# A change to a kernel

A Trainium2 kernel in raw Bass. Each change is traced through the code before it is run; then its result is given, and at the end why.

## The inputs

From the reference program:

~~~python
kernel_name = 'mk_seq_preln_d1_jaxref_r8_d2c7a4'
_drawn_inputs = setup_inputs
def setup_inputs(seed: int=0):
    np.random.seed(seed)
    _w = jnp.asarray
    def _L0_attn_setup():
        import jax, jax.numpy as jnp
        import numpy as np
        key = jax.random.key(seed)
        kx, kt = jax.random.split(key)
        b, n, d = (4, 512, 128)
        x = jax.random.normal(kx, (b, n, d), dtype=jnp.float32)
        t = jax.random.normal(kt, (n, d), dtype=jnp.float32)
        return {'x': x, 't': t}
    _L0_attn_in = _L0_attn_setup()
    def _L0_ffn_setup():
        import jax, jax.numpy as jnp
        import numpy as np
        D = 128
        N_EXP = 8
        TOP_K = 1
        key = jax.random.key(seed)
        ks = jax.random.split(key, 7)
        s = 0.02
        return {'x': jax.random.normal(ks[0], (4, 256, D), jnp.float32), 'gate_w': jax.random.normal(ks[1], (D, N_EXP), jnp.float32) * s, 'gate_b': jnp.zeros((N_EXP,), jnp.float32), 'w1': jax.random.normal(ks[2], (N_EXP, D, 4 * D), jnp.float32) * s, 'b1': jnp.zeros((N_EXP, 4 * D), jnp.float32), 'w2': jax.random.normal(ks[3], (N_EXP, 4 * D, D), jnp.float32) * s, 'b2': jnp.zeros((N_EXP, D), jnp.float32)}
    _L0_ffn_in = _L0_ffn_setup()
    _d = {'L0_attn_x': _L0_attn_in['x'], 'L0_attn_t': _L0_attn_in['t'], 'L0_ffn_gate_w': _L0_ffn_in['gate_w'], 'L0_ffn_gate_b': _L0_ffn_in['gate_b'], 'L0_ffn_w1': _L0_ffn_in['w1'], 'L0_ffn_b1': _L0_ffn_in['b1'], 'L0_ffn_w2': _L0_ffn_in['w2'], 'L0_ffn_b2': _L0_ffn_in['b2']}
    _x0 = _d['L0_attn_x']
    _d['L0_attn_x'] = jax.random.normal(jax.random.fold_in(jax.random.key(seed), 1), (4, 512, 128), dtype=_x0.dtype)
    del _x0
    return _d
def setup_inputs(seed=0):
    import zlib
    import numpy as np
    out = dict(_drawn_inputs(seed))
    spreads = {'L0_ffn_gate_b': (0.0, 0.8), 'L0_ffn_b1': (0.0, 0.8), 'L0_ffn_b2': (0.0, 2.0)}
    factors = {'L0_ffn_gate_w': 8.0, 'L0_ffn_w1': 8.0, 'L0_ffn_w2': 8.0}
    for name, (base, spread) in spreads.items():
        noise = np.random.default_rng([zlib.crc32(name.encode()), seed]).standard_normal(out[name].shape)
        drawn = base * np.exp(spread * noise) if base else spread * noise
        out[name] = jnp.asarray(drawn.astype(out[name].dtype))
    for name, factor in factors.items():
        out[name] = (out[name] * factor).astype(out[name].dtype)
    return out
~~~

## The kernel

This version passes the check below. Parts that the changes do not touch are left out, as marked.

~~~python
from contextlib import ExitStack
import concourse.bass as bass
from concourse import mybir
P = 128
ALU = mybir.AluOpType
ACT = mybir.ActivationFunctionType
F32 = mybir.dt.float32
I32 = mybir.dt.int32
U32 = mybir.dt.uint32
AX_X = mybir.AxisListType.X
B, N, D = 4, 512, 128
BLK = 2
S = N // BLK // P
KT = N // 2 // P
G = BLK * B * S
NE = 8
FF = 512
C = FF // P
EPS = 1e-5
ROW = D + 4
RSTD, MR, WGT, TOK = D, D + 1, D + 2, D + 3
HG = G // BLK
CH = BLK * S
REGION = 2 * B * N
BLANK = NE * REGION - P
FIXED = NE
MOVING = (HG * P + (HG - 1) * P + NE * (P - 1)) // P
TILES = FIXED + MOVING
CORE = FIXED + HG + NE - 2
NOB = 8
NW = 8
AHEAD = 3
NX = 4
WARM = 9
ON_ACT = (1, 4, 4, 4)
M_ID, M_RANK, M_ALT, M_PICK, M_CARRY = 0, P, 2 * P, 2 * P + 2, 2 * P + 2 + NE * B
M_IOTA = M_CARRY + NE * (B + 1)
M_REG = M_IOTA + 1
M_SEED = M_REG + NE
M_FIRST = M_SEED + NE
M_COLS = M_FIRST + NE
def build(nc, x, taps, gate_w, gate_b, w1, b1, w2, b2, fwd, inv, misc, tok, out):
    with ExitStack() as ctx:
        def sb(name, shape, dt=F32):
            return ctx.enter_context(nc.sbuf_tensor(name, shape, dt))
        def sem(name):
            return ctx.enter_context(nc.semaphore(name))
# ... lines 48 to 53 left out
        ones_sb = sb("ones_sb", [P, P])
# ... lines 55 to 72 left out
        rows = sb("rows", [P, G, ROW])
        xT = sb("xT", [P, G, P])
        lg, df, ex, sc, pos = (sb(n, [P, CH, NE, B]) for n in ("lg", "df", "ex", "sc", "pos"))
        oh = sb("oh", [P, CH, NE, 1 + B])
        cum = sb("cum", [P, CH, NE, 1 + B])
        red = sb("red", [P, CH, 4, B])
        seed1 = sb("seed1", [P, NE])
        cnti = sb("cnti", [P, 2, NE], I32)
        ends = sb("ends", [P, 2, NE])
        cmp = sb("cmp", [P, 5, NE])
        ecnt = sb("ecnt", [P, 3])
        over = sb("over", [P, 1])
        overs = sb("overs", [P, MOVING])
        mask = sb("mask", [P, MOVING], I32)
        idx = sb("idx", [P, MOVING], U32)
        eidx = sb("eidx", [P, 1], I32)
        usedi = sb("usedi", [P, 1], I32)
        tfirst = sb("tfirst", [P, 1], I32)
        slot = sb("slot", [P, G], U32)
        blank = sb("blank", [P, ROW])
        xs = sb("xs", [P, TILES, ROW])
        xsn = sb("xsn", [P, NX, D])
        xsT = sb("xsT", [P, NX, P])
        wst = sb("wst", [P, NW, C, P])
        hT = sb("hT", [P, 2, C, P])
        yb = sb("yb", [P, NOB, D])
        ob = sb("ob", [P, NOB, D])
        warm = sb("warm", [P, 2])
        ps = ctx.enter_context(nc.psum_tensor("ps", [P, 8, 512], F32))
        scratch = nc.dram_tensor("scratch", [NE * REGION, ROW], F32)
# ... lines 103 to 107 left out
        dve_step, ones_set, half_set, blank_set = (sem(n) for n in ("dve_step", "ones_set", "half_set", "blank_set"))
# ... lines 109 to 112 left out
        x_spec = sem("x_spec")
        x0k0, x0k1, x1k0, x1k0_sum = sem("x0k0"), sem("x0k1"), sem("x1k0"), sem("x1k0_sum")
        y0_spec = [sem(f"y0_spec{kt}") for kt in range(KT)]
        y1a_spec = [sem(f"y1a_spec{kt}") for kt in range(KT)]
        y1b_spec = [sem(f"y1b_spec{kt}") for kt in range(KT)]
        y_conv, x1_done, bn_done = sem("y_conv"), sem("x1_done"), sem("bn_done")
        tok_set = sem("tok_set")
        xt_psum, xt_done, logits = sem("xt_psum"), sem("xt_done"), sem("logits")
        df_done, ex_done, oh_done, cum_done, ranked = (sem(n) for n in ("df_done", "ex_done", "oh_done", "cum_done", "ranked"))
        seeded, blanks_out, overs_done, mask_psum = (sem(n) for n in ("seeded", "blanks_out", "overs_done", "mask_psum"))
        tfirst_done, eidx_done, slot_done = sem("tfirst_done"), sem("eidx_done"), sem("slot_done")
        rows_out = [sem(f"rows_out{i}") for i in range(BLK)]
        xs_in = [sem(f"xs_in{n}") for n in range(TILES)]
        xsn_done, xsT_psum, xsT_done = sem("xsn_done"), sem("xsT_psum"), sem("xsT_done")
        wst_in = [sem(f"wst_in{n}") for n in range(NW)]
        h_psum, h_done = sem("h_psum"), sem("h_done")
        y_psum, yb_done, o_done = sem("y_psum"), sem("yb_done"), sem("o_done")
        o_out = [sem(f"o_out{n}") for n in range(NOB)]
        xng = xn.rearrange("p k s b d -> p (k s b) d")
        ident = misc_sb[:, M_ID:M_ID + P]
# ... lines 133 to 136 left out
        iota = misc_sb[:, M_IOTA:M_REG]
        region = misc_sb[:, M_REG:M_SEED]
        seed = misc_sb[:, M_SEED:M_FIRST]
        tile_row = misc_sb[:, M_FIRST:M_COLS]
        bank = [6, 7, 2, 3]
        lg_ps = [ps[:, bank[c], 0:NE * B] for c in range(CH)]
        rank_ps = [ps[:, bank[c], NE * B:2 * NE * B] for c in range(CH)]
        mask_ps = ps[:, bank[CH - 1], 3 * NE * B:3 * NE * B + MOVING]
        tot_ps = [ps[:, bank[c], 2 * NE * B:2 * NE * B + NE] for c in range(CH)]
        def x_group(g):
            k, s, b = g // HG, g // B % S, g % B
            return x_sb[:, k, b, s, :]
        def load_groups(n):
            return [n // 2 * HG + s * B + n % 2 * 2 + b for s in range(S) for b in range(2)]
        def x_normalized(eng, n):
            eng.wait_ge(xn_act, sum(ON_ACT[:n]))
            eng.wait_ge(xn_dve, sum(4 - a for a in ON_ACT[:n]))
        def halves(a, k, h):
            return a.rearrange("p (k s h b) -> p k h s b", k=BLK, s=S, h=2)[:, k, h]
        def flat(a):
            return a.rearrange("p e g -> p (e g)")
        def by_group(a):
            return a.rearrange("p e g -> p g e")
        def all_e(a):
            return a.unsqueeze(1).to_broadcast([P, NE, B])
        def one(e):
            return slice(e, e + 1) if type(e) is int else bass.ds(e, 1)
        def expert_of(eng, t):
            if t < FIXED:
                return t
            return eng.value_load(eidx[t - FIXED:t - FIXED + 1, 0:1], min_val=0, max_val=NE - 1)
        def tiles_used(eng):
            eng.wait_ge(eidx_done, 1)
            return eng.value_load(usedi[0:1, 0:1], min_val=0, max_val=MOVING)
        def all_tiles(eng, tiles):
            tiles(0, FIXED)
            used = tiles_used(eng)
            tiles(FIXED, CORE)
            with eng.If(used > CORE - FIXED):
                tiles(CORE, TILES)
        block = ctx.enter_context(nc.Block())
        @block.sync
        def _(sp):
            xv = x.rearrange("b (k p s) d -> k p b (s d)", k=BLK, s=S)
            def load_x(k, h):
                sp.dma_start(x_sb[:, k, 2 * h:2 * h + 2].rearrange("p b s d -> p b (s d)"),
                             xv[k, :, 2 * h:2 * h + 2, :]).then_inc(x_in[k][h], 16)
            def load_fwd(kt):
                n = S * 2 * P
                sp.dma_start(fwd_sb[:, kt].rearrange("p b c d -> p (b c d)"), fwd[:, kt * n:(kt + 1) * n]
                             ).then_inc(fwd_in[kt], 16)
# ... lines 188 to 192 left out
            load_x(1, 1)
            sp.dma_start(inv_sb.rearrange("p a b c d -> p (a b c d)"), inv).then_inc(inv_in, 16)
            sp.wait_ge(blank_set, 2)
            sp.dma_start(scratch.ap().rearrange("(e r) c -> r e c", e=NE)[0:P],
                         blank[:].unsqueeze(1).to_broadcast([P, NE, ROW])).then_inc(blanks_out, 16)
            sp.dma_start(b2_sb.rearrange("p e d -> p (e d)"),
                         b2.rearrange("e d -> (e d)").partition_broadcast(P)).then_inc(b2_in, 16)
            for u in range(FIXED):
                sp.dma_start(wst[:, u].rearrange("p c q -> p (c q)"), w1[u]).then_inc(wst_in[u], 16)
            sp.dma_start(w2_sb.rearrange("p e c d -> p (e c) d"),
                         w2.rearrange("e (c p) d -> p (e c) d", c=C)).then_inc(w2_in, 16)
            sp.wait_ge(rows_out[0], 16 * HG)
            for u in range(FIXED):
                sp.dma_start(xs[:, u, :], scratch[u * REGION:u * REGION + P, :]).then_inc(xs_in[u], 16)
            def first_row(u):
                return sp.value_load(tfirst[u - FIXED:u - FIXED + 1, 0:1], min_val=0, max_val=BLANK)
            def load_rows(u, r):
                sp.dma_start(xs[:, u, :], scratch[bass.ds(r, P), :]).then_inc(xs_in[u], 16)
            def load_w1(u, r):
                sp.wait_ge(h_psum, u - NW + 1)
                sp.dma_start(wst[:, u % NW].rearrange("p c q -> p (c q)"),
                             w1[bass.ds(r // REGION, 1)].rearrange("e d f -> d (e f)")).then_inc(wst_in[u % NW], 16)
            def load_tile(u):
                r = first_row(u)
                load_rows(u, r)
                load_w1(u, r)
            def stores_done(end):
                for n in range(NOB):
                    sp.wait_ge(o_out[n], 16 * len(range(n, end, NOB)))
            sp.wait_ge(tfirst_done, 1)
            r = {}
            for u in range(FIXED, FIXED + AHEAD):
                r[u] = first_row(u)
                load_w1(u, r[u])
            sp.wait_ge(rows_out[1], 16 * HG)
            for u in range(FIXED, FIXED + AHEAD):
                load_rows(u, r[u])
            for u in range(FIXED + AHEAD, CORE):
                load_tile(u)
            used = tiles_used(sp)
            stores_done(CORE)
            with sp.If(used > CORE - FIXED):
                for u in range(CORE, TILES):
                    load_tile(u)
                stores_done(TILES)
        @block.scalar
        def _(act):
            act.dma_start(t_sb.rearrange("p k s d -> p k (s d)"),
# ... lines 241 to 248 left out
            def normalize_x(n):
                act.wait_ge(nmr_done, n + 1)
                for g in load_groups(n)[:ON_ACT[n]]:
                    nc.scalar.activation(xng[:, g, :], x_group(g), ACT.Identity, bias=nmr[:, g:g + 1],
                                         scale=rstd[:, g:g + 1]).then_inc(xn_act, 1)
            def taps_out(kt):
                act.wait_ge(t_spec, kt + 1)
                nc.scalar.activation(ts[:, kt, :, ::2, :], ps[:, 6 + kt, :].rearrange("p (k r d) -> p k r d", k=BLK, r=2),
                                     ACT.Copy).then_inc(t_copied, 1)
# ... lines 258 to 270 left out
            def transposed(c):
                act.wait_ge(xt_psum, c + 1)
                nc.scalar.activation(xT[:, B * c:B * c + B, :].rearrange("p g d -> p (g d)"),
                                     ps[:, bank[c], :], ACT.Copy).then_inc(xt_done, 1)
            def gate_exp(c):
                act.wait_ge(df_done, c + 1)
                nc.scalar.activation(flat(ex[:, c]), flat(df[:, c]), ACT.Exp).then_inc(ex_done, 1)
# ... lines 278 to 285 left out
            nc.scalar.activation(warm[:, 0:1], half[:, 0:1], ACT.Gelu)
            def tiles(first, end):
                for t in range(first, end):
                    par = t % 2
                    e = expert_of(act, t)
                    act.wait_ge(h_psum, t + 1)
                    if t >= 2:
                        act.wait_ge(y_psum, t - 1)
                    for c in range(C):
                        nc.scalar.activation(hT[:, par, c, :], ps[:, 4 + par, c * P:(c + 1) * P], ACT.Gelu,
                                             bias=b1_sb[:, one(e), c]).then_inc(h_done, 1)
            all_tiles(act, tiles)
        @block.gpsimd
        def _(pool):
            nc.gpsimd.memset(ones_sb[:], 1.0).then_inc(ones_set, 1)
            nc.gpsimd.memset(half[:], -0.5).then_inc(half_set, 1)
            nc.gpsimd.memset(blank[:, 0:TOK], 0.0).then_inc(blank_set, 1)
            nc.gpsimd.memset(blank.bitcast(I32)[:, TOK:TOK + 1], B * N).then_inc(blank_set, 1)
            pool.wait_ge(half_set, 1)
            def inv_sqrt(n, r, v, w, m, mr):
                pool.wait_ge(var_done, n + 1)
                nc.gpsimd.tensor_tensor(r, v, w, ALU.pow).then_inc(rstd_done, 1)
                pool.wait_ge(rstd_done, n + 1)
                nc.gpsimd.tensor_tensor(mr, m, r, ALU.mult).then_inc(nmr_done, 1)
            for n in range(2 * BLK):
                inv_sqrt(n, *(halves(a, n // 2, n % 2) for a in (rstd, var, half, nmr, nmr)))
            pool.wait_ge(t_copied, KT)
            pool.wait_ge(alt_done, 2)
            nc.gpsimd.tensor_tensor(k1[:, :, 0, :], ts[:, :, 1, 0, :], t_alt[:, :, 1, :], ALU.subtract).then_inc(k1_done, 1)
            nc.gpsimd.tensor_tensor(k1[:, :, 1, :], t_alt[:, :, 2, :], ts[:, :, 1, 2, :], ALU.subtract).then_inc(k1_done, 1)
            nc.gpsimd.tensor_tensor(k1[:, :, 2, :], t_alt[:, :, 0, :], ts[:, :, 1, 2, :], ALU.add).then_inc(k1_done, 1)
            pool.wait_ge(tok_in, 16)
            nc.gpsimd.tensor_copy(rows.bitcast(I32)[:, :, TOK], tok_sb[:]).then_inc(tok_set, 1)
            def add_parts(kt, term, done):
                nc.gpsimd.tensor_tensor(pr[:, kt, term, 0], pr[:, kt, term, 0], pr[:, kt, term, 1], ALU.add
                                        ).then_inc(done, 1)
# ... lines 322 to 327 left out
            def inv_sqrt_x1(c):
                g0, g1 = B * c, B * c + B
                inv_sqrt(2 * BLK + c, rows[:, g0:g1, RSTD], var[:, g0:g1], half[:, g0:g1],
                         mv[:, g0:g1, 0], rows[:, g0:g1, MR])
            def scatter(c):
                pool.wait_ge(slot_done, c + 1)
                for g in range(B * c, B * c + B):
                    nc.gpsimd.indirect_dma_start(
                        out=scratch.ap(), out_offset=bass.IndirectOffsetOnAxis(ap=slot[:, g:g + 1], axis=0),
                        in_=rows[:, g, :], in_offset=None).then_inc(rows_out[c // S], 16)
            inv_sqrt_x1(0)
            pool.wait_ge(x1k0, 1)
# ... lines 340 to 347 left out
            inv_sqrt_x1(3)
            pool.wait_ge(nmr_done, 2 * BLK + CH)
            scatter(2)
            scatter(3)
            def tiles(first, end):
                for t in range(first, end):
                    to = xs.bitcast(U32)[:, t, TOK:TOK + 1] if t < FIXED else idx[:, t - FIXED:t - FIXED + 1]
                    pool.wait_ge(o_done, t + 1)
                    nc.gpsimd.indirect_dma_start(
                        out=out, out_offset=bass.IndirectOffsetOnAxis(ap=to, axis=0),
                        in_=ob[:, t % NOB, :], in_offset=None, bounds_check=B * N - 1, oob_is_err=False
                    ).then_inc(o_out[t % NOB], 16)
            all_tiles(pool, tiles)
        @block.vector
        def _(dve):
            done = [0]
            def link(ins):
                done[0] += 1
                ins.then_inc(dve_step, 1)
                dve.wait_ge(dve_step, done[0])
            def bn(groups, src):
                for g in groups:
                    last = nc.vector.bn_stats(st[:, g, :], src(g))
                return last
            def aggregate(groups, part):
                for g in groups:
                    last = nc.vector.bn_aggr(mv[:, g, :], st[:, g, :])
                link(last)
                return nc.vector.tensor_scalar(part(var), part(mv[:, :, 1]), EPS, None, ALU.add)
            def stats_x(n):
                def part(a):
                    return halves(a, n // 2, n % 2)
                dve.wait_ge(x_in[n // 2][n % 2], 16)
                link(bn(load_groups(n), x_group))
                aggregate(load_groups(n), part)
                nc.vector.tensor_scalar(part(nmr), part(mv[:, :, 0]), -1.0, None, ALU.mult).then_inc(var_done, 1)
            def normalize_x(n):
                dve.wait_ge(rstd_done, n + 1)
                for g in load_groups(n)[ON_ACT[n]:]:
                    nc.vector.tensor_scalar(xng[:, g, :], x_group(g), mv[:, g, 0:1], rstd[:, g:g + 1],
                                            ALU.subtract, ALU.mult).then_inc(xn_dve, 1)
            stats_x(0)
            dve.wait_ge(misc_in, 16)
            nc.vector.tensor_copy(oh[:, 0, :, 0], seed).then_inc(seeded, 1)
            nc.vector.tensor_scalar(seed1[:], seed, 1.0, None, ALU.add)
            normalize_x(0)
            stats_x(1)
            stats_x(2)
            stats_x(3)
            def times_re(kt, term, spec, taps_k, b0, b1):
                spec = spec.rearrange("p r (b d) -> p r b d", d=D)
                to = pr[:, kt, term, 0, :, b0 * D:b1 * D].rearrange("p r (b d) -> p r b d", d=D)
                re = taps_k[:, 0, :].unsqueeze(1).unsqueeze(1).to_broadcast([P, 2, b1 - b0, D])
                return nc.vector.tensor_tensor(to, spec, re, ALU.mult)
            def times_im(kt, term, spec, taps_k, b0, b1):
                spec = spec.rearrange("p r (b d) -> p r b d", d=D)
                to = pr[:, kt, term, 1, :, b0 * D:b1 * D].rearrange("p r (b d) -> p r b d", d=D)
                im = taps_k[:, 1:3, :].unsqueeze(2).to_broadcast([P, 2, b1 - b0, D])
                return nc.vector.tensor_tensor(to, spec[:, ::-1], im, ALU.mult)
            def x0_times(kt, h, term, taps_k):
                spec = ps[:, 2 * h + kt, :].rearrange("p (r n) -> p r n", r=2)
                times_re(kt, term, spec, taps_k, 2 * h, 2 * h + 2)
                return times_im(kt, term, spec, taps_k, 2 * h, 2 * h + 2)
            def x1_times_re(kt):
                dve.wait_ge(x_spec, 8 + 2 * kt + 2)
                return times_re(kt, 2, ps[:, 4 * (1 - kt):4 * (1 - kt) + 2, :], ts[:, kt, 0], 0, B)
            def x1_times_im(kt):
                return times_im(kt, 2, ps[:, 4 * (1 - kt):4 * (1 - kt) + 2, :], ts[:, kt, 0], 0, B)
            def add_parts(kt):
                return nc.vector.tensor_tensor(pr[:, kt, 2, 0], pr[:, kt, 2, 0], pr[:, kt, 2, 1], ALU.add)
# ... lines 418 to 424 left out
            dve.wait_ge(gw_psum, 1)
            nc.vector.scalar_tensor_tensor(gwc[:], ps[:, 7, 0:NE], -1.0 / D, gw_sb[:], ALU.mult, ALU.add).then_inc(gwc_done, 1)
            dve.wait_ge(k1_done, 3)
            for kt in range(KT):
                for h in range(2):
                    x0_times(kt, h, 1, k1[:, kt]).then_inc(x0k1, 1)
            def sum_x1(c):
                k, s = c // S, c % S
                dve.wait_ge(y_conv, c + 1)
                nc.vector.tensor_tensor(rows[:, B * c:B * c + B, 0:D], x_sb[:, k, :, s, :],
                                        ps[:, bank[c], :].rearrange("p (b d) -> p b d", d=D), ALU.add).then_inc(x1_done, 1)
                dve.wait_ge(x1_done, c + 1)
                return bn(range(B * c, B * c + B), lambda g: rows[:, g, 0:D])
            def stats_x1(c):
                aggregate(range(B * c, B * c + B), lambda a: a[:, B * c:B * c + B]).then_inc(var_done, 1)
            def make_x1(c):
                link(sum_x1(c))
                stats_x1(c)
            def choose(c):
                lg_v = lg_ps[c].rearrange("p (e g) -> p e g", g=B)
                dve.wait_ge(rstd_done, 2 * BLK + c + 1)
                dve.wait_ge(logits, c + 1)
                link(nc.vector.tensor_tensor(lg[:, c], lg_v, all_e(rows[:, B * c:B * c + B, RSTD]), ALU.mult))
                link(nc.vector.tensor_tensor(lg[:, c], lg[:, c], gb_sb[:].unsqueeze(2).to_broadcast([P, NE, B]), ALU.add))
                link(nc.vector.tensor_reduce(red[:, c, 0], by_group(lg[:, c]), AX_X, ALU.max))
                nc.vector.tensor_tensor(df[:, c], lg[:, c], all_e(red[:, c, 0]), ALU.subtract).then_inc(df_done, 1)
                dve.wait_ge(df_done, c + 1)
                link(nc.vector.scalar_tensor_tensor(flat(sc[:, c]), flat(df[:, c]), 0.0, pick, ALU.is_ge, ALU.mult))
                link(nc.vector.tensor_reduce(red[:, c, 1], by_group(sc[:, c]), AX_X, ALU.max))
                nc.vector.tensor_tensor(oh[:, c, :, 1:], sc[:, c], all_e(red[:, c, 1]), ALU.is_equal).then_inc(oh_done, 1)
                dve.wait_ge(oh_done, c + 1)
                dve.wait_ge(seeded, c + 1)
                nc.vector.tensor_tensor_scan(flat(cum[:, c]), carry, flat(oh[:, c]), 0.0, ALU.mult, ALU.add).then_inc(cum_done, 1)
                if c % S == 0:
                    dve.wait_ge(cum_done, c + 1)
                    nc.vector.tensor_copy(oh[:, c + 1, :, 0], cum[:, c, :, B]).then_inc(seeded, 1)
            def weigh(c):
                dve.wait_ge(ex_done, c + 1)
                link(nc.vector.tensor_reduce(red[:, c, 2], by_group(ex[:, c]), AX_X, ALU.add))
                nc.vector.reciprocal(rows[:, B * c:B * c + B, WGT], red[:, c, 2])
            def place(c):
                dve.wait_ge(ranked, c + 1)
                link(nc.vector.tensor_tensor(pos[:, c], rank_ps[c].rearrange("p (e g) -> p e g", g=B), oh[:, c, :, 1:], ALU.mult))
                link(nc.vector.tensor_reduce(red[:, c, 3], by_group(pos[:, c]), AX_X, ALU.add))
                nc.vector.tensor_copy(slot[:, B * c:B * c + B], red[:, c, 3]).then_inc(slot_done, 1)
            def restart():
                nc.vector.scalar_tensor_tensor(oh[:, S, :, 0], tot_ps[S - 1], 1.0 / P, seed1[:], ALU.mult, ALU.max).then_inc(seeded, 1)
            def plan():
                tot = tot_ps[CH - 1]
                end, start = ends[:, 0], ends[:, 1]
                link(nc.vector.scalar_tensor_tensor(cnti[:, 0], tot, -1.0, region, ALU.add, ALU.subtract))
                link(nc.vector.tensor_scalar(cnti[:, 1], cnti[:, 0], 7, None, ALU.logical_shift_right))
                link(nc.vector.tensor_tensor_scan(end, ones_sb[:, 0:NE], cnti[:, 1], 0.0, ALU.mult, ALU.add))
                nc.vector.tensor_scalar(cmp[:, 0], end, iota, None, ALU.is_le)
                link(nc.vector.tensor_tensor(start, end, cnti[:, 1], ALU.subtract))
                nc.vector.tensor_reduce(ecnt[:, 0:1], cmp[:, 0], AX_X, ALU.add)
                nc.vector.scalar_tensor_tensor(cmp[:, 1], start, iota, cmp[:, 0], ALU.is_le, ALU.subtract)
                link(nc.vector.scalar_tensor_tensor(cmp[:, 2], start, float(-P), tile_row, ALU.mult, ALU.add))
                nc.vector.scalar_tensor_tensor(cmp[:, 4], tot, float(-P), cmp[:, 1], ALU.add, ALU.mult)
                link(nc.vector.scalar_tensor_tensor(cmp[:, 3], cmp[:, 2], float(P), cmp[:, 1], ALU.add, ALU.mult))
                nc.vector.tensor_reduce(ecnt[:, 2:3], cmp[:, 4], AX_X, ALU.add)
                link(nc.vector.tensor_reduce(ecnt[:, 1:2], cmp[:, 3], AX_X, ALU.add))
                nc.vector.scalar_tensor_tensor(tfirst[:], ecnt[:, 1:2], float(BLANK), ecnt[:, 2:3], ALU.add, ALU.min).then_inc(tfirst_done, 1)
                nc.vector.tensor_copy(usedi[0:1, :], end[0:1, NE - 1:NE])
                nc.vector.tensor_scalar(eidx[:], ecnt[:, 0:1], float(NE - 1), None, ALU.min).then_inc(eidx_done, 1)
                dve.wait_ge(tfirst_done, 1)
                link(nc.vector.scalar_tensor_tensor(over[:], ecnt[:, 1:2], float(BLANK), tfirst[:], ALU.add, ALU.subtract))
                nc.vector.tensor_scalar(overs[:], ident[:, 0:MOVING], over[:], None, ALU.mult).then_inc(overs_done, 1)
            def mask_rows():
                dve.wait_ge(mask_psum, 1)
                link(nc.vector.tensor_scalar(mask[:], mask_ps, iota, float(B * N), ALU.is_gt, ALU.mult))
            def finish(t):
                par = t % NOB
                e = expert_of(dve, t)
                w = xs[:, t, WGT:WGT + 1]
                nc.vector.scalar_tensor_tensor(yb[:, par, :].unsqueeze(1), b2_sb[:, one(e), :], w,
                                               xs[:, t, 0:D].unsqueeze(1), ALU.mult, ALU.add).then_inc(yb_done, 1)
                if t >= NOB:
                    dve.wait_ge(o_out[par], 16 * (t // NOB))
                dve.wait_ge(yb_done, t + 1)
                dve.wait_ge(y_psum, t + 1)
                nc.vector.scalar_tensor_tensor(ob[:, par, :], ps[:, 6 + t % 2, 0:D], w, yb[:, par, :],
                                               ALU.mult, ALU.add).then_inc(o_done, 1)
            def normalize_rows(u):
                dve.wait_ge(xs_in[u], 16)
                if u >= NX:
                    dve.wait_ge(xsT_psum, u - NX + 1)
                nc.vector.tensor_scalar(xsn[:, u % NX, :], xs[:, u, 0:D], xs[:, u, RSTD:RSTD + 1], xs[:, u, MR:MR + 1],
                                        ALU.mult, ALU.subtract).then_inc(xsn_done, 1)
                if u >= FIXED:
                    n = u - FIXED
                    nc.vector.tensor_tensor(idx[:, n:n + 1], xs.bitcast(I32)[:, u, TOK:TOK + 1], mask[:, n:n + 1], ALU.add)
            def transposed(u):
                dve.wait_ge(xsT_psum, u + 1)
                if u >= NX:
                    dve.wait_ge(h_psum, u - NX + 1)
                nc.vector.tensor_copy(xsT[:, u % NX, :], ps[:, u % 2, 0:P]).then_inc(xsT_done, 1)
            def into(first, end):
                normalize_rows(first)
                normalize_rows(first + 1)
                transposed(first)
                if first + 2 < end:
                    normalize_rows(first + 2)
                transposed(first + 1)
            def onward(first, end, end_of_all):
                for t in range(first, end):
                    if t + 3 < end_of_all:
                        normalize_rows(t + 3)
                    if t + 2 < end_of_all:
                        transposed(t + 2)
                    if t >= 1 and t != CORE:
                        finish(t - 1)
                    if t == 0:
                        place(3)
                    elif t == 1:
                        plan()
                    elif t == 3:
                        mask_rows()
            def tiles():
                dve.wait_ge(b2_in, 16)
                normalize_rows(0)
                normalize_rows(1)
                transposed(0)
                place(2)
                transposed(1)
                normalize_rows(2)
                choose(3)
                weigh(3)
                onward(0, FIXED - 3, CORE)
                transposed(FIXED - 1)
                finish(FIXED - 4)
                finish(FIXED - 3)
                normalize_rows(FIXED)
                transposed(FIXED)
                finish(FIXED - 2)
                normalize_rows(FIXED + 1)
                normalize_rows(FIXED + 2)
                transposed(FIXED + 1)
                used = tiles_used(dve)
                onward(FIXED, CORE, CORE)
                finish(CORE - 1)
                with dve.If(used > CORE - FIXED):
                    into(CORE, TILES)
                    onward(CORE, TILES, TILES)
                    finish(TILES - 1)
            x1_times_re(0)
            make_x1(0)
            x1_times_im(0).then_inc(x1k0, 1)
# ... lines 573 to 579 left out
            dve.wait_ge(x1k0_sum, 1)
            nc.vector.tensor_tensor(pr[:, 0, 2, 0], pr[:, 0, 2, 0], pr[:, 0, 1, 0], ALU.add).then_inc(y1b_spec[0], 1)
            x1_times_re(1)
            place(1)
            link(x1_times_im(1))
            add_parts(1).then_inc(y1b_spec[1], 1)
            restart()
            make_x1(2)
            make_x1(3)
            choose(2)
            weigh(2)
            tiles()
        @block.tensor
        def _(pe):
            def transform(dst, kt, ri, rhs):
                for s in range(S):
                    last = nc.tensor.matmul(dst, fwd_sb[:, kt, s, ri, :], rhs[s], start=(s == 0), stop=(s == S - 1))
                return last
# ... lines 598 to 614 left out
            def x1_spectrum(kt, ri):
                transform(ps[:, 4 * (1 - kt) + ri, :], kt, ri, [xn[:, 1, s, :, :] for s in range(S)]).then_inc(x_spec, 1)
# ... lines 617 to 621 left out
            pe.wait_ge(gate_in, 32)
            nc.tensor.matmul(ps[:, 7, 0:NE], ones_sb[:], gw_sb[:], start=True, stop=True).then_inc(gw_psum, 1)
            x_normalized(pe, 4)
            for ri in range(2):
                x1_spectrum(0, ri)
            def inverse(c, kt, term, first, last_one):
                for ri in range(2):
                    last = nc.tensor.matmul(ps[:, bank[c], :], inv_sb[:, kt, ri, c % S, :], pr[:, kt, term, 0, ri, :],
                                            start=first and ri == 0, stop=last_one and ri == 1)
                if last_one:
                    last.then_inc(y_conv, 1)
            def transposes(c):
                pe.wait_ge(x1_done, c + 1)
                for b in range(B):
                    last = nc.tensor.transpose(ps[:, bank[c], b * P:(b + 1) * P], rows[:, B * c + b, 0:D], ident)
                last.then_inc(xt_psum, 1)
            def gate_logits(c):
                lg_v = lg_ps[c].rearrange("p (e g) -> p g e", g=B)
                pe.wait_ge(gwc_done, 1)
                pe.wait_ge(xt_done, c + 1)
                for b in range(B):
                    last = nc.tensor.matmul(lg_v[:, b, :], xT[:, B * c + b, :], gwc[:], start=True, stop=True)
                last.then_inc(logits, 1)
            def keep_warm(n):
                for _ in range(n):
                    nc.tensor.matmul(ps[:, 1, 0:P], ones_sb[:], ones_sb[:], start=True, stop=True)
# ... lines 648 to 691 left out
            def transpose_rows(u):
                pe.wait_ge(xsn_done, u + 1)
                if u >= 2:
                    pe.wait_ge(xsT_done, u - 1)
                nc.tensor.transpose(ps[:, u % 2, 0:P], xsn[:, u % NX, :], ident).then_inc(xsT_psum, 1)
            def hidden(u):
                pe.wait_ge(xsT_done, u + 1)
                pe.wait_ge(wst_in[u % NW], 16 * (u // NW + 1))
                if u >= 2:
                    pe.wait_ge(h_done, C * (u - 1))
                for c in range(C):
                    last = nc.tensor.matmul(ps[:, 4 + u % 2, c * P:(c + 1) * P], wst[:, u % NW, c, :], xsT[:, u % NX, :],
                                            start=True, stop=True)
                last.then_inc(h_psum, 1)
            def project(t):
                e = expert_of(pe, t)
                if t >= 2:
                    pe.wait_ge(o_done, t - 1)
                for c in range(C):
                    pe.wait_ge(h_done, C * t + c + 1)
                    last = nc.tensor.matmul(ps[:, 6 + t % 2, 0:D], hT[:, t % 2, c, :], w2_sb[:, one(e), c, :],
                                            start=(c == 0), stop=(c == C - 1))
                last.then_inc(y_psum, 1)
            def into(first):
                transpose_rows(first)
                transpose_rows(first + 1)
                hidden(first)
            def onward(first, end, end_of_all):
                for t in range(first, end):
                    if t + 2 < end_of_all:
                        transpose_rows(t + 2)
                    if t + 1 < end_of_all:
                        hidden(t + 1)
                    if t == 0:
                        ranks(3)
                    project(t)
                    if t == 2:
                        pe.wait_ge(overs_done, 1)
                        nc.tensor.matmul(mask_ps, ones_sb[:], overs[:], start=True, stop=True).then_inc(mask_psum, 1)
            into(0)
            onward(0, FIXED - 2, CORE)
            hidden(FIXED - 1)
            transpose_rows(FIXED)
            project(FIXED - 2)
            hidden(FIXED)
            transpose_rows(FIXED + 1)
            project(FIXED - 1)
            used = tiles_used(pe)
            onward(FIXED, CORE, CORE)
            with pe.If(used > CORE - FIXED):
                into(CORE)
                onward(CORE, TILES, TILES)
_INS = ['L0_attn_x', 'L0_attn_t', 'L0_ffn_gate_w', 'L0_ffn_gate_b', 'L0_ffn_w1', 'L0_ffn_b1', 'L0_ffn_w2', 'L0_ffn_b2']
def _constants(np):
    L = 2 * N // BLK
    k = np.arange(L // 2)
# ... lines 748 to 758 left out
    misc[:, M_CARRY:M_IOTA] = np.tile(np.arange(B + 1) > 0, NE)
# ... lines 760 to 767 left out
def kernel(**inputs):
# ... lines 769 to 776 left out
    for name, a in named:
        arrays[f"in_{name}_dram"] = a
        args.append(nc.dram_tensor(f"in_{name}_dram", a.shape, _mybir.dt.from_np(a.dtype), kind="ExternalInput").ap())
    out = nc.dram_tensor("out_0_dram", (B * N, D), _mybir.dt.float32, kind="ExternalOutput").ap()
# ... lines 781 to 784 left out
~~~

## The check

Each version is built for the chip and then run in the instruction-level simulator with its race detector on. The run must end, and the outputs must be finite and agree with the reference within bounds. A version can fail by a data race, a semaphore race, a deadlock, NaN or inf, wrong values, a read of memory that it has not written, or a refusal by the build. The simulator fills memory that was never written with NaN and refuses most reads of bytes that still belong to an earlier tile. The race detector takes semaphore waits and drains, with what follows from them, as order. Queue order serves between TensorE's matmuls and transposes, except in the row-tile case below; on another engine it does not order a compute instruction's write after an earlier compute instruction's read, whatever the distance. It also counts as data races, when nothing orders them, two engines on one PSUM bank and 32-partition quadrant, reads included; two matmuls from different row tiles of one tiling mode into one bank and quadrant; and two Pool instructions in which different Q7 cores both read or both write the same 16 partitions, the cores being counted from each operand's start partition. A wait on an engine's compute instruction covers its earlier compute instructions. Most reads of SBUF or PSUM bytes last written under another tensor's name are refused, padding included.

## Change 1, to the kernel above

~~~diff
--- before.py
+++ after.py
@@ -23,13 +23,14 @@
 CH = BLK * S
 REGION = 2 * B * N
 BLANK = NE * REGION - P
-FIXED = NE
-MOVING = (HG * P + (HG - 1) * P + NE * (P - 1)) // P
-TILES = FIXED + MOVING
-CORE = FIXED + HG + NE - 2
+EARLY = NE
+MOVING = (G * P - EARLY * P // 2 + NE * (P - 1)) // P
+TILES = EARLY + MOVING
+CORE = G + NE // 2
 NOB = 8
 NW = 8
 AHEAD = 3
+LEAD = 4
 NX = 4
 WARM = 9
 ON_ACT = (1, 4, 4, 4)
@@ -76,15 +77,25 @@
         oh = sb("oh", [P, CH, NE, 1 + B])
         cum = sb("cum", [P, CH, NE, 1 + B])
         red = sb("red", [P, CH, 4, B])
-        seed1 = sb("seed1", [P, NE])
         cnti = sb("cnti", [P, 2, NE], I32)
         ends = sb("ends", [P, 2, NE])
         cmp = sb("cmp", [P, 5, NE])
         ecnt = sb("ecnt", [P, 3])
         over = sb("over", [P, 1])
+        tile_no = sb("tile_no", [P, EARLY])
+        tile_off = sb("tile_off", [P, EARLY])
+        elen = sb("elen", [P, NE])
+        eend = sb("eend", [P, 1 + NE])
+        erow = sb("erow", [P, 4, NE])
+        past = sb("past", [P, EARLY, 1 + NE])
+        own = sb("own", [P, 3, EARLY, NE])
+        esum = sb("esum", [P, 4, EARLY])
+        later = sb("later", [P, 2, NE])
+        efirst = sb("efirst", [P, EARLY], I32)
+        eexp = sb("eexp", [P, EARLY], I32)
         overs = sb("overs", [P, MOVING])
-        mask = sb("mask", [P, MOVING], I32)
-        idx = sb("idx", [P, MOVING], U32)
+        mask = sb("mask", [P, TILES], I32)
+        idx = sb("idx", [P, TILES], U32)
         eidx = sb("eidx", [P, 1], I32)
         usedi = sb("usedi", [P, 1], I32)
         tfirst = sb("tfirst", [P, 1], I32)
@@ -121,6 +132,7 @@
         df_done, ex_done, oh_done, cum_done, ranked = (sem(n) for n in ("df_done", "ex_done", "oh_done", "cum_done", "ranked"))
         seeded, blanks_out, overs_done, mask_psum = (sem(n) for n in ("seeded", "blanks_out", "overs_done", "mask_psum"))
         tfirst_done, eidx_done, slot_done = sem("tfirst_done"), sem("eidx_done"), sem("slot_done")
+        efirst_done, eexp_done = sem("efirst_done"), sem("eexp_done")
         rows_out = [sem(f"rows_out{i}") for i in range(BLK)]
         xs_in = [sem(f"xs_in{n}") for n in range(TILES)]
         xsn_done, xsT_psum, xsT_done = sem("xsn_done"), sem("xsT_psum"), sem("xsT_done")
@@ -162,17 +174,19 @@
         def one(e):
             return slice(e, e + 1) if type(e) is int else bass.ds(e, 1)
         def expert_of(eng, t):
-            if t < FIXED:
-                return t
-            return eng.value_load(eidx[t - FIXED:t - FIXED + 1, 0:1], min_val=0, max_val=NE - 1)
+            if t == 0:
+                eng.wait_ge(eexp_done, 1)
+            if t < EARLY:
+                return eng.value_load(eexp[0:1, t:t + 1], min_val=0, max_val=NE - 1)
+            return eng.value_load(eidx[t - EARLY:t - EARLY + 1, 0:1], min_val=0, max_val=NE - 1)
         def tiles_used(eng):
             eng.wait_ge(eidx_done, 1)
             return eng.value_load(usedi[0:1, 0:1], min_val=0, max_val=MOVING)
         def all_tiles(eng, tiles):
-            tiles(0, FIXED)
+            tiles(0, EARLY)
             used = tiles_used(eng)
-            tiles(FIXED, CORE)
-            with eng.If(used > CORE - FIXED):
+            tiles(EARLY, CORE)
+            with eng.If(used > CORE - EARLY):
                 tiles(CORE, TILES)
         block = ctx.enter_context(nc.Block())
         @block.sync
@@ -197,19 +211,16 @@
                          blank[:].unsqueeze(1).to_broadcast([P, NE, ROW])).then_inc(blanks_out, 16)
             sp.dma_start(b2_sb.rearrange("p e d -> p (e d)"),
                          b2.rearrange("e d -> (e d)").partition_broadcast(P)).then_inc(b2_in, 16)
-            for u in range(FIXED):
-                sp.dma_start(wst[:, u].rearrange("p c q -> p (c q)"), w1[u]).then_inc(wst_in[u], 16)
             sp.dma_start(w2_sb.rearrange("p e c d -> p (e c) d"),
                          w2.rearrange("e (c p) d -> p (e c) d", c=C)).then_inc(w2_in, 16)
-            sp.wait_ge(rows_out[0], 16 * HG)
-            for u in range(FIXED):
-                sp.dma_start(xs[:, u, :], scratch[u * REGION:u * REGION + P, :]).then_inc(xs_in[u], 16)
             def first_row(u):
-                return sp.value_load(tfirst[u - FIXED:u - FIXED + 1, 0:1], min_val=0, max_val=BLANK)
+                at = efirst[0:1, u:u + 1] if u < EARLY else tfirst[u - EARLY:u - EARLY + 1, 0:1]
+                return sp.value_load(at, min_val=0, max_val=BLANK)
             def load_rows(u, r):
                 sp.dma_start(xs[:, u, :], scratch[bass.ds(r, P), :]).then_inc(xs_in[u], 16)
             def load_w1(u, r):
-                sp.wait_ge(h_psum, u - NW + 1)
+                if u >= NW:
+                    sp.wait_ge(h_psum, u - NW + 1)
                 sp.dma_start(wst[:, u % NW].rearrange("p c q -> p (c q)"),
                              w1[bass.ds(r // REGION, 1)].rearrange("e d f -> d (e f)")).then_inc(wst_in[u % NW], 16)
             def load_tile(u):
@@ -219,19 +230,28 @@
             def stores_done(end):
                 for n in range(NOB):
                     sp.wait_ge(o_out[n], 16 * len(range(n, end, NOB)))
+            r = {}
+            sp.wait_ge(efirst_done, 1)
+            for u in range(LEAD):
+                r[u] = first_row(u)
+                load_w1(u, r[u])
+            sp.wait_ge(rows_out[0], 16 * HG)
+            for u in range(LEAD):
+                load_rows(u, r[u])
+            for u in range(LEAD, EARLY):
+                load_tile(u)
             sp.wait_ge(tfirst_done, 1)
-            r = {}
-            for u in range(FIXED, FIXED + AHEAD):
+            for u in range(EARLY, EARLY + AHEAD):
                 r[u] = first_row(u)
                 load_w1(u, r[u])
             sp.wait_ge(rows_out[1], 16 * HG)
-            for u in range(FIXED, FIXED + AHEAD):
+            for u in range(EARLY, EARLY + AHEAD):
                 load_rows(u, r[u])
-            for u in range(FIXED + AHEAD, CORE):
+            for u in range(EARLY + AHEAD, CORE):
                 load_tile(u)
             used = tiles_used(sp)
             stores_done(CORE)
-            with sp.If(used > CORE - FIXED):
+            with sp.If(used > CORE - EARLY):
                 for u in range(CORE, TILES):
                     load_tile(u)
                 stores_done(TILES)
@@ -351,10 +371,9 @@
             scatter(3)
             def tiles(first, end):
                 for t in range(first, end):
-                    to = xs.bitcast(U32)[:, t, TOK:TOK + 1] if t < FIXED else idx[:, t - FIXED:t - FIXED + 1]
                     pool.wait_ge(o_done, t + 1)
                     nc.gpsimd.indirect_dma_start(
-                        out=out, out_offset=bass.IndirectOffsetOnAxis(ap=to, axis=0),
+                        out=out, out_offset=bass.IndirectOffsetOnAxis(ap=idx[:, t:t + 1], axis=0),
                         in_=ob[:, t % NOB, :], in_offset=None, bounds_check=B * N - 1, oob_is_err=False
                     ).then_inc(o_out[t % NOB], 16)
             all_tiles(pool, tiles)
@@ -388,8 +407,10 @@
                                             ALU.subtract, ALU.mult).then_inc(xn_dve, 1)
             stats_x(0)
             dve.wait_ge(misc_in, 16)
-            nc.vector.tensor_copy(oh[:, 0, :, 0], seed).then_inc(seeded, 1)
-            nc.vector.tensor_scalar(seed1[:], seed, 1.0, None, ALU.add)
+            nc.vector.tensor_scalar(oh[:, 0, :, 0], seed, 1.0, None, ALU.add).then_inc(seeded, 1)
+            nc.vector.tensor_copy(eend[:, 0:1], seed[:, 0:1])
+            nc.vector.tensor_scalar(tile_no[:], seed, P / REGION, None, ALU.mult)
+            nc.vector.tensor_scalar(tile_off[:], seed, P * P / REGION, float(P), ALU.mult, ALU.add)
             normalize_x(0)
             stats_x(1)
             stats_x(2)
@@ -455,7 +476,7 @@
                 dve.wait_ge(oh_done, c + 1)
                 dve.wait_ge(seeded, c + 1)
                 nc.vector.tensor_tensor_scan(flat(cum[:, c]), carry, flat(oh[:, c]), 0.0, ALU.mult, ALU.add).then_inc(cum_done, 1)
-                if c % S == 0:
+                if c + 1 < CH:
                     dve.wait_ge(cum_done, c + 1)
                     nc.vector.tensor_copy(oh[:, c + 1, :, 0], cum[:, c, :, B]).then_inc(seeded, 1)
             def weigh(c):
@@ -467,21 +488,51 @@
                 link(nc.vector.tensor_tensor(pos[:, c], rank_ps[c].rearrange("p (e g) -> p e g", g=B), oh[:, c, :, 1:], ALU.mult))
                 link(nc.vector.tensor_reduce(red[:, c, 3], by_group(pos[:, c]), AX_X, ALU.add))
                 nc.vector.tensor_copy(slot[:, B * c:B * c + B], red[:, c, 3]).then_inc(slot_done, 1)
-            def restart():
-                nc.vector.scalar_tensor_tensor(oh[:, S, :, 0], tot_ps[S - 1], 1.0 / P, seed1[:], ALU.mult, ALU.max).then_inc(seeded, 1)
+            def plan_early():
+                tot = tot_ps[S - 1]
+                start, end = eend[:, 0:NE], eend[:, 1:]
+                no = tile_no[:].unsqueeze(2).to_broadcast([P, EARLY, 1 + NE])
+                def all_t(a):
+                    return a.unsqueeze(1).to_broadcast([P, EARLY, a.shape[1]])
+                link(nc.vector.scalar_tensor_tensor(cnti[:, 0], tot, float(P // 2 - P), region, ALU.add, ALU.subtract))
+                link(nc.vector.tensor_scalar(cnti[:, 1], cnti[:, 0], 7, None, ALU.logical_shift_right))
+                link(nc.vector.tensor_tensor_scan(end, ones_sb[:, 0:NE], cnti[:, 1], 0.0, ALU.mult, ALU.add))
+                link(nc.vector.tensor_scalar(end, end, float(EARLY), None, ALU.min))
+                nc.vector.tensor_tensor(past[:], all_t(eend[:]), no, ALU.is_le)
+                nc.vector.scalar_tensor_tensor(erow[:, 0], start, float(-P), region, ALU.mult, ALU.add)
+                link(nc.vector.tensor_tensor(elen[:], end, start, ALU.subtract))
+                nc.vector.tensor_tensor(own[:, 0], past[:, :, 0:NE], past[:, :, 1:], ALU.subtract)
+                nc.vector.tensor_reduce(esum[:, 0], past[:, :, 1:], AX_X, ALU.add)
+                link(nc.vector.tensor_scalar(erow[:, 1], elen[:], float(P), float(P), ALU.mult, ALU.add))
+                nc.vector.scalar_tensor_tensor(own[:, 1], all_t(erow[:, 0]), float(-BLANK), own[:, 0], ALU.add, ALU.mult)
+                nc.vector.scalar_tensor_tensor(own[:, 2], all_t(tot), float(-P), own[:, 0], ALU.add, ALU.mult)
+                link(nc.vector.tensor_scalar(eexp[:], esum[:, 0], float(NE - 1), None, ALU.min))
+                nc.vector.tensor_reduce(esum[:, 1], own[:, 1], AX_X, ALU.add)
+                link(nc.vector.tensor_reduce(esum[:, 2], own[:, 2], AX_X, ALU.add))
+                link(nc.vector.scalar_tensor_tensor(esum[:, 3], esum[:, 1], float(BLANK), tile_off[:], ALU.add, ALU.add))
+                nc.vector.tensor_tensor(efirst[:], esum[:, 3], esum[:, 2], ALU.min).then_inc(efirst_done, 1)
+                dve.wait_ge(efirst_done, 1)
+                link(nc.vector.tensor_tensor(esum[:, 0], esum[:, 3], efirst[:], ALU.subtract))
+                nc.vector.tensor_scalar(mask[:, 0:EARLY], esum[:, 0], iota, float(B * N), ALU.is_gt, ALU.mult).then_inc(eexp_done, 1)
+            def plan_later():
+                tot = tot_ps[S - 1]
+                link(nc.vector.tensor_tensor(erow[:, 2], tot, region, ALU.subtract))
+                link(nc.vector.tensor_tensor(erow[:, 3], erow[:, 1], erow[:, 2], ALU.min))
+                nc.vector.tensor_tensor(later[:, 0], erow[:, 3], region, ALU.add)
+                link(nc.vector.tensor_tensor(later[:, 1], erow[:, 3], tile_row, ALU.add))
             def plan():
                 tot = tot_ps[CH - 1]
                 end, start = ends[:, 0], ends[:, 1]
-                link(nc.vector.scalar_tensor_tensor(cnti[:, 0], tot, -1.0, region, ALU.add, ALU.subtract))
+                link(nc.vector.scalar_tensor_tensor(cnti[:, 0], tot, float(P - 1), later[:, 0], ALU.add, ALU.subtract))
                 link(nc.vector.tensor_scalar(cnti[:, 1], cnti[:, 0], 7, None, ALU.logical_shift_right))
                 link(nc.vector.tensor_tensor_scan(end, ones_sb[:, 0:NE], cnti[:, 1], 0.0, ALU.mult, ALU.add))
                 nc.vector.tensor_scalar(cmp[:, 0], end, iota, None, ALU.is_le)
                 link(nc.vector.tensor_tensor(start, end, cnti[:, 1], ALU.subtract))
                 nc.vector.tensor_reduce(ecnt[:, 0:1], cmp[:, 0], AX_X, ALU.add)
                 nc.vector.scalar_tensor_tensor(cmp[:, 1], start, iota, cmp[:, 0], ALU.is_le, ALU.subtract)
-                link(nc.vector.scalar_tensor_tensor(cmp[:, 2], start, float(-P), tile_row, ALU.mult, ALU.add))
+                link(nc.vector.scalar_tensor_tensor(cmp[:, 2], start, float(-P), later[:, 1], ALU.mult, ALU.add))
                 nc.vector.scalar_tensor_tensor(cmp[:, 4], tot, float(-P), cmp[:, 1], ALU.add, ALU.mult)
-                link(nc.vector.scalar_tensor_tensor(cmp[:, 3], cmp[:, 2], float(P), cmp[:, 1], ALU.add, ALU.mult))
+                link(nc.vector.tensor_tensor(cmp[:, 3], cmp[:, 2], cmp[:, 1], ALU.mult))
                 nc.vector.tensor_reduce(ecnt[:, 2:3], cmp[:, 4], AX_X, ALU.add)
                 link(nc.vector.tensor_reduce(ecnt[:, 1:2], cmp[:, 3], AX_X, ALU.add))
                 nc.vector.scalar_tensor_tensor(tfirst[:], ecnt[:, 1:2], float(BLANK), ecnt[:, 2:3], ALU.add, ALU.min).then_inc(tfirst_done, 1)
@@ -492,7 +543,7 @@
                 nc.vector.tensor_scalar(overs[:], ident[:, 0:MOVING], over[:], None, ALU.mult).then_inc(overs_done, 1)
             def mask_rows():
                 dve.wait_ge(mask_psum, 1)
-                link(nc.vector.tensor_scalar(mask[:], mask_ps, iota, float(B * N), ALU.is_gt, ALU.mult))
+                link(nc.vector.tensor_scalar(mask[:, EARLY:], mask_ps, iota, float(B * N), ALU.is_gt, ALU.mult))
             def finish(t):
                 par = t % NOB
                 e = expert_of(dve, t)
@@ -511,9 +562,7 @@
                     dve.wait_ge(xsT_psum, u - NX + 1)
                 nc.vector.tensor_scalar(xsn[:, u % NX, :], xs[:, u, 0:D], xs[:, u, RSTD:RSTD + 1], xs[:, u, MR:MR + 1],
                                         ALU.mult, ALU.subtract).then_inc(xsn_done, 1)
-                if u >= FIXED:
-                    n = u - FIXED
-                    nc.vector.tensor_tensor(idx[:, n:n + 1], xs.bitcast(I32)[:, u, TOK:TOK + 1], mask[:, n:n + 1], ALU.add)
+                nc.vector.tensor_tensor(idx[:, u:u + 1], xs.bitcast(I32)[:, u, TOK:TOK + 1], mask[:, u:u + 1], ALU.add)
             def transposed(u):
                 dve.wait_ge(xsT_psum, u + 1)
                 if u >= NX:
@@ -536,6 +585,7 @@
                         finish(t - 1)
                     if t == 0:
                         place(3)
+                        plan_later()
                     elif t == 1:
                         plan()
                     elif t == 3:
@@ -550,20 +600,20 @@
                 normalize_rows(2)
                 choose(3)
                 weigh(3)
-                onward(0, FIXED - 3, CORE)
-                transposed(FIXED - 1)
-                finish(FIXED - 4)
-                finish(FIXED - 3)
-                normalize_rows(FIXED)
-                transposed(FIXED)
-                finish(FIXED - 2)
-                normalize_rows(FIXED + 1)
-                normalize_rows(FIXED + 2)
-                transposed(FIXED + 1)
+                onward(0, EARLY - 3, CORE)
+                transposed(EARLY - 1)
+                finish(EARLY - 4)
+                finish(EARLY - 3)
+                normalize_rows(EARLY)
+                transposed(EARLY)
+                finish(EARLY - 2)
+                normalize_rows(EARLY + 1)
+                normalize_rows(EARLY + 2)
+                transposed(EARLY + 1)
                 used = tiles_used(dve)
-                onward(FIXED, CORE, CORE)
+                onward(EARLY, CORE, CORE)
                 finish(CORE - 1)
-                with dve.If(used > CORE - FIXED):
+                with dve.If(used > CORE - EARLY):
                     into(CORE, TILES)
                     onward(CORE, TILES, TILES)
                     finish(TILES - 1)
@@ -583,7 +633,7 @@
             place(1)
             link(x1_times_im(1))
             add_parts(1).then_inc(y1b_spec[1], 1)
-            restart()
+            plan_early()
             make_x1(2)
             make_x1(3)
             choose(2)
@@ -729,16 +779,16 @@
                         pe.wait_ge(overs_done, 1)
                         nc.tensor.matmul(mask_ps, ones_sb[:], overs[:], start=True, stop=True).then_inc(mask_psum, 1)
             into(0)
-            onward(0, FIXED - 2, CORE)
-            hidden(FIXED - 1)
-            transpose_rows(FIXED)
-            project(FIXED - 2)
-            hidden(FIXED)
-            transpose_rows(FIXED + 1)
-            project(FIXED - 1)
+            onward(0, EARLY - 2, CORE)
+            hidden(EARLY - 1)
+            transpose_rows(EARLY)
+            project(EARLY - 2)
+            hidden(EARLY)
+            transpose_rows(EARLY + 1)
+            project(EARLY - 1)
             used = tiles_used(pe)
-            onward(FIXED, CORE, CORE)
-            with pe.If(used > CORE - FIXED):
+            onward(EARLY, CORE, CORE)
+            with pe.If(used > CORE - EARLY):
                 into(CORE)
                 onward(CORE, TILES, TILES)
 _INS = ['L0_attn_x', 'L0_attn_t', 'L0_ffn_gate_w', 'L0_ffn_gate_b', 'L0_ffn_w1', 'L0_ffn_b1', 'L0_ffn_w2', 'L0_ffn_b2']
~~~

### Trace

1. The diff, hunk by hunk.
- Constants: EARLY=8, MOVING=(2048-512+1016)//128=19, TILES=27, CORE=20, LEAD=4. They resize idx, mask, xs, xs_in.
- New SBUF buffers: tile_no, tile_off, elen, eend, erow, past, own, esum, later, efirst, eexp. seed1 goes. mask and idx become TILES wide.
- New semaphores efirst_done, eexp_done.
- expert_of loads eexp for t<8, after an eexp_done wait at t==0.
- Sync queue: fixed w1 and row loads removed; early tiles are loaded through efirst, LEAD first.
- Pool: output scatter offsets all come from idx.
- Vector start: oh[:,0,:,0], eend column 0, tile_no, tile_off from seed.
- choose: the seed copy runs for c=0,1,2.
- restart replaced by plan_early; plan_later added; plan uses later.
- mask_rows writes columns 8 on; normalize_rows always writes idx.
- onward: plan_later at t==0 after place(3). Remaining lines rename FIXED.

2. Seeds. Are the seeded counts intact? The start gives 1, choose(0) 2, choose(1) 3, choose(2) 4. choose(c) waits c+1, so 1, 2, 3, 4, met one by one. restart formerly gave the third. The copy reads cum after the cum_done wait on c+1. Consistent.

3. plan_early, dependencies. Each producer feeding the next line is behind a link: cnti[0], cnti[1], end, and the min are linked. past and erow[0] precede the link on elen, which covers earlier instructions. own[0] and esum[0] precede the link on erow[1]; own[1], own[2] precede the link on eexp; esum[1] precedes the link on esum[2]; esum[3] is linked. efirst is waited for by efirst_done before esum[0] is rewritten from it. tile_no, tile_off and eend column 0 are written at the start, many links earlier. Nothing stale.

4. plan_early, operands. past is [P,8,9]; all_t(eend) broadcasts [P,9], and no broadcasts tile_no [P,8]: shapes agree. The two reads of tot each have one PSUM input, the other being SBUF, which the Trainium skill's PSUM page allows (at most one tensor input from PSUM). Legal.

5. plan_early, values. _constants is partly left out, so seed, region and tile_row are not printed; the scales P/REGION and P*P/REGION fit seed=e*REGION/P, which gives tile_no=e and tile_off=(e+1)*128. With region=e*REGION and seeds one higher, tot=e*REGION+128+count. cnti is then (count+64)>>7. For count 130: 194>>7=1 early tile, first row region+128. For count 70: 134>>7=1, first clamped to tot-128=region+70, so blank rows come in with token 2048, which bounds_check=B*N-1 drops. A tile number with no owner has own=0 and esum[2]=0, so efirst=0; esum[3]-efirst exceeds iota everywhere and masks every row. Under that reading the values hold.

6. eexp_done. It rides on the mask write, after eexp and efirst. ACT, PE and Vector each call expert_of(…,0) first in their tile loops, so each waits before loading. Pool reads idx[:,t] after o_done t+1; finish(t) follows normalize_rows(t) on Vector. Closed.

7. Sync queue. `load_w1(u)` for u<8 skips h_psum, and slots wst 0..7 are first uses; hidden(u) waits wst_in[u]>=16, met by that load. For u=8 it waits h_psum>=1, slot 0 free after hidden(0). Row loads u=0..7 follow rows_out[0]>=128. Early windows end at or below the block-0 tot, and block-1 ranks continue from there, so the actual bytes differ. Closed.

8. plan_later. It reads `tot = tot_ps[S - 1]`, that is tot_ps[1]: bank[1]=7, columns 2*32=64 to 71. Formerly this total was last read by restart, before make_x1(2); now Vector reads it at onward t==0, after place(3). Who else touches bank 7 then? `project(t)` writes `ps[:, 6 + t % 2, 0:D]`, so project(1) writes bank 7, columns 0 to 127, all 128 partitions, over the same bytes.

9. Is project(1) held until plan_later is done? PE order: into(0) is transpose_rows(0), transpose_rows(1), hidden(0); t=0 is transpose_rows(2), hidden(1), ranks(3), project(0); t=1 is transpose_rows(3), hidden(2), project(1). Waits up to project(1):
- transpose_rows(3): xsn_done>=4, from normalize_rows(3); xsT_done>=2.
- hidden(2): xsT_done>=3, from transposed(2); h_done>=4; wst_in[2].
- project(1): h_done 5 to 8. The o_done wait is only for t>=2. Its expert_of waits nothing.
Vector order at t=0: normalize_rows(3), transposed(2), place(3), plan_later. So xsn_done 4 and xsT_done 3 both come before plan_later.

10. Could another route close it? ACT's tile 1 waits h_psum>=2 and no Vector semaphore of plan_later; its y_psum wait starts at t=2. plan_later raises only dve_step through link; in the printed lines only Vector waits on that. The next Vector increments, xsn_done 5, xsT_done 4, yb_done 1, o_done 1 and tfirst_done, come later; o_done>=1 first binds project(2). ranks is left out, but it stands before project(0), and place(3) itself waits ranked>=4, which ranks(3) presumably supplies, so ranks(3) cannot wait for plan_later without a cycle. In fact place(3)'s ranked wait pushes plan_later behind ranks(3), near project(0) and project(1).

11. Consequence. Nothing orders the PSUM read of bank 7 in `erow[:, 2]` against project(1)'s four matmuls into it. The Trainium skill says two engines on one bank and quadrant collide at any address. If the matmul lands first, tot is also replaced by projection data.

12. Remaining places. plan reads tot_ps[3] in bank 3, and mask_ps is there too; project uses only 6 and 7, hidden 4 and 5, transposes 0 and 1, so those stay clear. erow[1] is linked early; later[0] is covered by the link on later[1] before plan. stores_done counts for CORE=20 and TILES=27 follow the loops.

13. Weighing. One fault stands: the unordered read of bank 7 by plan_later against the write by project(1), missing order on every schedule, so the race detector should meet it whichever comes first. Wrong values could follow only behind it. Steps 2 to 7 show no earlier failure. The forecast is a data race.

Verdict before the run: it fails with a data race (chance of passing: 4 in 100).

### Result

The version failed with a data race.

~~~text
PsumBankConflict: PSUM bank conflict (core 0): PE WRITE(ps) and the earlier DVE READ(ps) both use PSUM bank 7, partitions 0-31, and nothing orders them: the earlier instruction is DVE instruction #196 and engine PE is only synchronized with DVE instructions through #192.
Prior Instruction I-2358 : DVE TensorTensor out=[dt.float32@erow_set+16:[[32, 128], [1, 8]]] in=[dt.float32@ps_set+3648:[[4096, 128], [1, 8]], dt.float32@misc_sb_set+331:[[355, 128], [1, 8]]] op=AluOpType.subtract  update:S[dve_step]++1
Current Instruction I-3361 :  PE Matmult out=[dt.float32@ps_set+3584:[[4096, 128], [1, 128]]] in=[dt.float32@w2_sb_set:R[PE_tmp_3359][[4096, 128], [1, 128]], dt.float32@hT_set+512:[[1024, 128], [1, 128]]] start_tensor_calc=True stop_tensor_calc=False tile_size=(128, 128) tile_position=(0, 0) 
~~~

## Trying a fix

Steps 8 to 11 found it: I-2358, DVE #196, reads `tot_ps[1]` at 3648 = 7*512+64; project(1)'s I-3361 writes from 3584, while PE knows DVE only through #192. A repair can finish this read earlier; `plan_early` already reads that total, so the subtraction moves there.

~~~diff
--- before.py
+++ after.py
@@ -501,4 +501,5 @@
                 nc.vector.tensor_tensor(past[:], all_t(eend[:]), no, ALU.is_le)
                 nc.vector.scalar_tensor_tensor(erow[:, 0], start, float(-P), region, ALU.mult, ALU.add)
+                nc.vector.tensor_tensor(erow[:, 2], tot, region, ALU.subtract)
                 link(nc.vector.tensor_tensor(elen[:], end, start, ALU.subtract))
                 nc.vector.tensor_tensor(own[:, 0], past[:, :, 0:NE], past[:, :, 1:], ALU.subtract)
@@ -516,6 +517,4 @@
                 nc.vector.tensor_scalar(mask[:, 0:EARLY], esum[:, 0], iota, float(B * N), ALU.is_gt, ALU.mult).then_inc(eexp_done, 1)
             def plan_later():
-                tot = tot_ps[S - 1]
-                link(nc.vector.tensor_tensor(erow[:, 2], tot, region, ALU.subtract))
                 link(nc.vector.tensor_tensor(erow[:, 3], erow[:, 1], erow[:, 2], ALU.min))
                 nc.vector.tensor_tensor(later[:, 0], erow[:, 3], region, ALU.add)
~~~

`erow[:, 2]` is now written in `plan_early`, ahead of the link on `elen`, so its reader in `plan_later` is ordered and touches only SBUF. project(1) follows `transpose_rows(3)`, whose `xsn_done` wait covers all of `plan_early`. The total is the same and no semaphore count or space changes. The remaining risk is a fault hidden behind the first: the wrong reading of a left-out constant, or a race in later tiles. Chance of passing: 88 in 100.

The patched version passed the check.

The run confirms that moving the subtraction closes the conflict and that no further fault shows; it ran in the simulator, not on a chip. The patch cures the fault and gives up nothing of the early planning. The forecast's "no semaphore count or space changes" is false in its first part: the dropped `link` takes one increment from `dve_step`, harmlessly, since `done[0]` counts along.

## Why change 1 failed

The deciding rule, two engines on one bank and quadrant with nothing ordering them, is in the check. The Trainium skill's PSUM page makes it a chip hazard: an overlap raises a collision error and returns wrong data. Whether the accesses overlap on a chip was not run. Before the change, the deleted `restart` read this total ahead of `make_x1(2)`, well before the tiles.

The trace in hindsight. The verdict before the run was right. Steps 8 and 9 decided it, by naming the write over the total and the newest Vector increments that PE needs before it. The gap between the two Vector instruction numbers in the message equals place(3)'s three instructions plus the subtract.

Step 5 rested on `_constants`, partly left out, for seed and region, and step 10 partly on the left-out `ranks`. The patched version keeps the early-planning arithmetic and its semaphores, so its pass bears out, in the simulator and on the inputs checked, the values of step 5 and the handoffs of steps 6 and 7. The trace named no second fault, and the run of the patched version showed none.

To carry over. When a change moves a PSUM read later in an engine's program, list the accesses by other engines to that bank and quadrant that it can now meet, and check that each is ordered against it, directly or through other engines. Here a semaphore raised by the read or by a later Vector compute instruction, and waited for by the matmul or by an earlier instruction in the TensorE queue, gives that order. A wait met by an earlier Vector instruction does not cover the read.
